# A change to a kernel

A Trainium2 kernel in Tile for eight cores. Each change is traced through the code before it is run; then its result is given, and at the end why.

## The inputs

From the reference program:

~~~python
kernel_name = 'mk_prb_d1_jaxref_r8_5c19c8'
~~~

The reference program's inputs, by name, type and shape, before any split over the cores:

~~~text
L0_attn_x: bfloat16 [2, 1024, 256]
L0_attn_Wq: bfloat16 [16, 256, 16]
L0_attn_bq: bfloat16 [16, 16]
L0_attn_Wk: bfloat16 [16, 256, 16]
L0_attn_bk: bfloat16 [16, 16]
L0_attn_Wv: bfloat16 [16, 256, 16]
L0_attn_bv: bfloat16 [16, 16]
L0_attn_Wo: bfloat16 [256, 256]
L0_attn_bo: bfloat16 [256]
L0_ffn_Wr: bfloat16 [256, 8]
L0_ffn_Wg: bfloat16 [8, 256, 256]
L0_ffn_Wu: bfloat16 [8, 256, 256]
L0_ffn_Wd: bfloat16 [8, 256, 256]
~~~

## The kernel

This version passes the check below.

~~~python
import concourse.bass as bass
import concourse.tile as tile
from concourse import mybir
from concourse.libnrt import PhysicalAddress, get_dma_mask_from_physical, logical_to_physical_core_id
F32, BF16, U32 = mybir.dt.float32, mybir.dt.bfloat16, mybir.dt.uint32
AF, ALU, AX = mybir.ActivationFunctionType, mybir.AluOpType, mybir.AxisListType
POOL = mybir.EngineType.Pool
ORDERED = {POOL, mybir.EngineType.PE, mybir.EngineType.Activation, mybir.EngineType.DVE, mybir.EngineType.SP}
SHIFT = 26.0
EPS = 1e-5
def input_shard_spec():
    grp = ("core_b", "hbm")
    return {
        "L0_attn_x": ("core_a", grp, None),
        "L0_attn_Wq": (grp, None, None),
        "L0_attn_bq": (grp, None),
        "L0_attn_Wk": (grp, None, None),
        "L0_attn_bk": (grp, None),
        "L0_attn_Wv": (grp, None, None),
        "L0_attn_bv": (grp, None),
    }
def bcast(ap, pos, n):
    a = list(ap.ap)
    a.insert(pos, [0, n])
    return bass.AP(tensor=ap.tensor, offset=ap.offset, ap=a)
def peers(arm):
    base = arm.logical - arm.logical % 8
    out = []
    for r in range(8):
        phys = logical_to_physical_core_id(base + r, arm.node_id_4, trn_type="TRN2")
        out.append((PhysicalAddress.from_phys(phys, node_id=arm.node_id_4), phys))
    return arm.logical % 8, out
def split_engines(mask, taken, n):
    mine = [e for e in range(16) if (mask & ~taken) >> e & 1][:n]
    assert len(mine) == n
    return sum(1 << e for e in mine)
def kernel(tc: tile.TileContext, ins: dict, outs: list) -> None:
    nc = tc.nc
    out = outs[0]
    x = ins["L0_attn_x"]
    with (
        tc.tile_pool(name="const", bufs=1) as cp,
        tc.tile_pool(name="work", bufs=2) as wp,
        tc.tile_pool(name="pt", bufs=4) as ptp,
        tc.tile_pool(name="ps_s", bufs=2, space=bass.MemoryType.PSUM) as ps_s,
        tc.tile_pool(name="ps_a", bufs=1, space=bass.MemoryType.PSUM) as ps_a,
        tc.tile_pool(name="ps_m", bufs=2, space=bass.MemoryType.PSUM) as ps_m,
        tc.tile_pool(name="ps_o", bufs=1, space=bass.MemoryType.PSUM) as ps_o,
    ):
        xT = [cp.tile([128, 4, 2, 128], BF16, name=f"xT{c}") for c in range(2)]
        y_rx = [cp.tile([128, 256], BF16, name=f"y_rx{c}") for c in range(2)]
        out_rx = cp.tile([128, 8, 2, 256], BF16, name="out_rx")
        nc.gpsimd.memset(out_rx[:, 0:4].bitcast(U32), 0)
        nc.vector.memset(out_rx[:, 4:8].bitcast(U32), 0)
        with (
            tc.collective(
                replica_groups=[list(range(8))],
                shared_outs=[xT[0][:], xT[1][:], y_rx[0][:], y_rx[1][:], out_rx[:]],
                sems=6,
            ) as cc,
            tc.manual_schedule(engines=ORDERED),
        ):
            body(tc, nc, cc, ins, out, cp, wp, ptp, ps_s, ps_a, ps_m, ps_o, xT, y_rx, out_rx)
def body(tc, nc, cc, ins, out, cp, wp, ptp, ps_s, ps_a, ps_m, ps_o, xT, y_rx, out_rx):
    s_x, s_y, s_o = cc.sems[0:2], cc.sems[2:4], cc.sems[4:6]
    x_sb = cp.tile([128, 2, 256], BF16, name="x_sb")
    nc.sync.dma_start(out=x_sb[:, 0, :], in_=ins["L0_attn_x"][0, 0:128, :])
    nc.scalar.dma_start(out=x_sb[:, 1, :], in_=ins["L0_attn_x"][0, 128:256, :])
    scr = cp.tile([128, 2], F32, name="scr")
    nc.vector.memset(scr[:], 1.0)
    nc.scalar.activation(out=scr[:, 0:1], in_=scr[:, 1:2], func=AF.Sqrt)
    wq = cp.tile([128, 2, 4, 32], BF16, name="wq")
    wk = cp.tile([128, 2, 4, 32], BF16, name="wk")
    wv = cp.tile([128, 2, 4, 16], BF16, name="wv")
    brow = cp.tile([1, 2, 4, 32], BF16, name="brow")
    ident = cp.tile([128, 128], BF16, name="ident")
    ones = cp.tile([128, 128], BF16, name="ones")
    qz = [cp.tile([128, 4, 512], BF16, name=f"qz{c}") for c in range(2)]
    nc.gpsimd.memset(wk[:].bitcast(U32), 0)
    nc.gpsimd.memset(wq[:].bitcast(U32), 0)
    nc.vector.memset(ones[:], 1.0)
    nc.gpsimd.affine_select(out=ident[:], in_=ones[:], pattern=[[1, 128]], compare_op=ALU.is_equal, fill=0.0, base=0, channel_multiplier=-1)
    nc.vector.memset(brow[:].bitcast(U32), 0)
    for c in range(2):
        nc.gpsimd.memset(qz[c][:].bitcast(U32), 0)
    vaug = cp.tile([128, 8, 4, 17], BF16, name="vaug")
    nc.vector.memset(vaug[:, :, :, 16:17], 1.0)
    iota8 = cp.tile([128, 8], F32, name="iota8")
    for e in range(8):
        nc.vector.memset(iota8[:, e:e + 1], float(e))
    nshift = cp.tile([128, 1], F32, name="nshift")
    nc.vector.memset(nshift[:], -SHIFT)
    wg, wu, wd = [], [], []
    wo = cp.tile([128, 2, 256], BF16, name="wo")
    bo = cp.tile([128, 256], BF16, name="bo")
    bv = cp.tile([128, 64], BF16, name="bv")
    wr = cp.tile([128, 2, 8], BF16, name="wr")
    def load_pair(lst, nm, e, gate=None):
        w = cp.tile([128, 4, 256], BF16, name=f"{nm}{e}")
        if gate is not None:
            nc.vector.tensor_copy(w[0:1, 0, 0:1], gate)
        nc.sync.dma_start(out=w[:], in_=ins[f"L0_ffn_{nm}"][e:e + 2, :, :].rearrange("e (k p) n -> p (e k) n", p=128))
        lst.extend([w[:, 0:2, :], w[:, 2:4, :]])
    load_pair(wg, "Wg", 0)
    load_pair(wu, "Wu", 0)
    for k in range(2):
        nc.scalar.dma_start(out=wq[:, k, :, 0:16], in_=ins["L0_attn_Wq"][:, k * 128:(k + 1) * 128, :].rearrange("h p d -> p h d"))
    nc.sync.dma_start(out=wr[:], in_=ins["L0_ffn_Wr"][:, :].rearrange("(k p) e -> p k e", p=128))
    for k in range(2):
        nc.sync.dma_start(out=wk[:, k, :, 0:16], in_=ins["L0_attn_Wk"][:, k * 128:(k + 1) * 128, :].rearrange("h p d -> p h d"))
    nc.sync.dma_start(out=brow[:, 0, :, 0:16], in_=ins["L0_attn_bq"][:, :].rearrange("(one h) d -> one h d", one=1))
    nc.sync.dma_start(out=brow[:, 1, :, 0:16], in_=ins["L0_attn_bk"][:, :].rearrange("(one h) d -> one h d", one=1))
    for k in range(2):
        nc.sync.dma_start(out=wv[:, k, :, :], in_=ins["L0_attn_Wv"][:, k * 128:(k + 1) * 128, :].rearrange("h p d -> p h d"))
    nc.sync.dma_start(out=bv[:], in_=bcast(ins["L0_attn_bv"][:, :].rearrange("h d -> (h d)"), 0, 128))
    stats = cp.tile([128, 2, 6], F32, name="stats")
    mv = cp.tile([128, 2, 2], F32, name="mv")
    rstd = cp.tile([128, 2], F32, name="rstd")
    nmean = cp.tile([128, 2], F32, name="nmean")
    xn = cp.tile([128, 2, 256], BF16, name="xn")
    xmine = cp.tile([128, 2, 2, 128], BF16, name="xmine")
    xr = cp.tile([128, 2, 2, 128], BF16, name="xr")
    def send_x(c):
        for arm in tc.SwitchCoreId([POOL], n=256):
            r, pa = peers(arm)
            me = pa[r][1]
            tr, taken = [], 0
            for g in range(4):
                to, phys = pa[r - r % 4 + g]
                m = split_engines(get_dma_mask_from_physical(me, phys), taken, 4)
                taken |= m
                tr.append(bass.RemoteDMATransfer(dma_engine_mask=m, srcs=[xmine[:, c]], dsts=[bass.Dst(xT[c][:, r % 4, :, :], rid=to.rid, pnc=to.pnc, write_sem=s_x[c].sem)]))
            cc.remote_dma_fused(tr)
    def norm_stats(t):
        nc.vector.bn_stats(stats[:, t, :], x_sb[:, t, :])
        nc.vector.bn_aggr(mv[:, t, :], stats[:, t, :])
        nc.vector.tensor_scalar(out=rstd[:, t:t + 1], in0=mv[:, t, 1:2], scalar1=EPS, scalar2=None, op0=ALU.add)
        nc.scalar.activation(out=rstd[:, t:t + 1], in_=rstd[:, t:t + 1], func=AF.Sqrt)
    def norm_apply(t):
        nc.vector.reciprocal(rstd[:, t:t + 1], rstd[:, t:t + 1])
        nc.vector.tensor_scalar(out=xn[:, t, :], in0=x_sb[:, t, :], scalar1=mv[:, t, 0:1], scalar2=rstd[:, t:t + 1], op0=ALU.subtract, op1=ALU.mult)
    def turn(dst, src, t, copy):
        p = ps_m.tile([128, 2, 128], BF16, tag="m")
        for k in range(2):
            nc.tensor.transpose(p[:, k, :], src[:, t, k * 128:(k + 1) * 128], ident[:])
        copy(dst[:, t], p[:])
    norm_stats(0)
    norm_stats(1)
    norm_apply(0)
    norm_apply(1)
    turn(xmine, xn, 0, nc.vector.tensor_copy)
    send_x(0)
    turn(xmine, xn, 1, nc.vector.tensor_copy)
    send_x(1)
    nc.vector.tensor_scalar(out=nmean[:], in0=mv[:, :, 0], scalar1=-1.0, scalar2=None, op0=ALU.mult)
    nc.scalar.activation(out=scr[:, 0:1], in_=scr[:, 1:2], func=AF.Exp)
    for t in range(2):
        turn(xr, x_sb, t, nc.scalar.copy)
    pl = ps_m.tile([128, 3, 8], F32, tag="m")
    for c in range(2):
        for k in range(2):
            nc.tensor.matmul(pl[:, c, :], lhsT=xr[:, c, k, :], rhs=wr[:, k, :], start=(k == 0), stop=(k == 1))
    for k in range(2):
        nc.tensor.matmul(pl[:, 2, :], lhsT=ones[:], rhs=wr[:, k, :], start=(k == 0), stop=(k == 1))
    pb = ps_o.tile([128, 2], F32, tag="mo")
    for j in range(2):
        nc.tensor.matmul(pb[:, j:j + 1], lhsT=brow[:, j, :, :], rhs=ones[0:1, 0:1], start=True, stop=True)
    cs = cp.tile([128, 8], F32, name="cs")
    nc.vector.tensor_copy(cs[:], pl[:, 2, :])
    bqf = cp.tile([128, 2], F32, name="bqf")
    nc.vector.tensor_copy(bqf[:], pb[:])
    lg = cp.tile([128, 2, 8], F32, name="lg")
    for c in range(2):
        nc.vector.scalar_tensor_tensor(out=lg[:, c, :], in0=cs[:], scalar=nmean[:, c:c + 1], in1=pl[:, c, :], op0=ALU.mult, op1=ALU.add)
    for c in range(2):
        nc.vector.tensor_scalar(out=lg[:, c, :], in0=lg[:, c, :], scalar1=rstd[:, c:c + 1], scalar2=None, op0=ALU.mult)
    top = cp.tile([128, 2, 8], F32, name="top")
    idx = cp.tile([128, 2, 8], U32, name="idx")
    for c in range(2):
        nc.vector.max_with_indices(out_max=top[:, c, :], out_indices=idx[:, c, :], in_=lg[:, c, :])
    idf = cp.tile([128, 2, 2], F32, name="idf")
    wt = cp.tile([128, 2, 2], F32, name="wt")
    nc.vector.tensor_tensor(out=wt[:, :, 1], in0=top[:, :, 1], in1=top[:, :, 0], op=ALU.subtract)
    nc.scalar.activation(out=wt[:, :, 1], in_=wt[:, :, 1], func=AF.Exp)
    nc.vector.tensor_copy(idf[:], idx[:, :, 0:2])
    den = cp.tile([128, 2], F32, name="den")
    nc.vector.tensor_scalar(out=den[:], in0=wt[:, :, 1], scalar1=1.0, scalar2=2.0, op0=ALU.add, op1=ALU.mult)
    nc.vector.reciprocal(wt[:, :, 0], den[:])
    nc.vector.tensor_tensor(out=wt[:, :, 1], in0=wt[:, :, 1], in1=wt[:, :, 0], op=ALU.mult)
    we = cp.tile([128, 2, 8], F32, name="we")
    we2 = cp.tile([128, 2, 8], F32, name="we2")
    web = cp.tile([128, 2, 8], BF16, name="web")
    for c in range(2):
        nc.vector.tensor_scalar(out=we[:, c, :], in0=iota8[:], scalar1=idf[:, c, 0:1], scalar2=wt[:, c, 0:1], op0=ALU.is_equal, op1=ALU.mult)
        nc.vector.tensor_scalar(out=we2[:, c, :], in0=iota8[:], scalar1=idf[:, c, 1:2], scalar2=wt[:, c, 1:2], op0=ALU.is_equal, op1=ALU.mult)
    nc.vector.tensor_tensor(out=web[:], in0=we[:], in1=we2[:], op=ALU.add)
    wb = cp.tile([128, 8, 256], BF16, name="wb")
    def make_wb(q):
        pw = ps_m.tile([128, 2, 256], F32, tag="m")
        for j in range(2):
            for c in range(2):
                nc.tensor.matmul(pw[:, j, c * 128:(c + 1) * 128], lhsT=web[:, c, 2 * q + j:2 * q + j + 1].to_broadcast([128, 128]), rhs=ident[:], start=True, stop=True)
        nc.scalar.copy(wb[:, 2 * q:2 * q + 2, :], pw[:])
    kT = cp.tile([128, 4, 2, 128], BF16, name="kT")
    qT = [cp.tile([128, 512], BF16, name=f"qT{c}") for c in range(2)]
    def do_k(c):
        p = ps_m.tile([128, 512], F32, tag="m")
        for k in range(2):
            nc.tensor.matmul(p[:], lhsT=wk[:, k, :, :], rhs=xT[c][:, :, k, :], start=(k == 0), stop=(k == 1))
        nc.scalar.activation(out=kT[:, :, c, :], in_=p[:].rearrange("p (g t) -> p g t", g=4), func=AF.Identity, bias=bqf[:, 1:2])
    def do_q(c):
        p = ps_m.tile([128, 512], F32, tag="m")
        for k in range(2):
            nc.tensor.matmul(p[:], lhsT=wq[:, k, :, :], rhs=xT[c][:, :, k, :], start=(k == 0), stop=(k == 1))
        nc.vector.tensor_scalar(out=qT[c][:], in0=p[:], scalar1=bqf[:, 0:1], scalar2=None, op0=ALU.add)
    def spread_q(c, hs):
        for h in hs:
            nc.vector.tensor_copy(qz[c][32 * h:32 * h + 32, h, :], qT[c][32 * h:32 * h + 32, :])
    def do_v(c):
        p = ps_m.tile([128, 4, 64], F32, tag="m")
        for g in range(4):
            for k in range(2):
                nc.tensor.matmul(p[:, g, :], lhsT=xT[c][:, g, k, :], rhs=wv[:, k, :, :], start=(k == 0), stop=(k == 1))
        nc.vector.tensor_tensor(out=vaug[:].rearrange("p (g c) h e -> p g c h e", c=2)[:, :, c, :, 0:16], in0=p[:].rearrange("p g (h d) -> p g h d", h=4), in1=bcast(bv[:].rearrange("p (h d) -> p h d", h=4), 1, 4), op=ALU.add)
    mo = ps_o.tile([128, 2, 256], F32, tag="mo")
    state = {"first": True}
    def acc_mo(c, lhsT, rhs):
        nc.tensor.matmul(mo[:, c, :], lhsT=lhsT, rhs=rhs, start=state["first"], stop=True, skip_group_check=True)
        state["first"] = False
    def moe_up(e, m):
        p = ps_m.tile([128, 2, 256], F32, tag="m")
        for k in range(2):
            nc.tensor.matmul(p[:, 0, :], lhsT=wg[e][:, k, m * 128:(m + 1) * 128], rhs=xmine[:, :, k, :], start=(k == 0), stop=(k == 1))
        for k in range(2):
            nc.tensor.matmul(p[:, 1, :], lhsT=wu[e][:, k, m * 128:(m + 1) * 128], rhs=xmine[:, :, k, :], start=(k == 0), stop=(k == 1))
        th = wp.tile([128, 256], BF16, tag="th")
        nc.scalar.activation(out=th[:], in_=p[:, 0, :], func=AF.Tanh, scale=0.5)
        h = wp.tile([128, 256], F32, tag="h")
        nc.vector.scalar_tensor_tensor(out=h[:], in0=th[:], scalar=1.0, in1=p[:, 0, :], op0=ALU.add, op1=ALU.mult)
        a = wp.tile([128, 256], BF16, tag="a")
        nc.vector.scalar_tensor_tensor(out=a[:], in0=h[:], scalar=14.0, in1=p[:, 1, :], op0=ALU.min, op1=ALU.mult)
        aw = wp.tile([128, 256], BF16, tag="aw", bufs=4)
        nc.gpsimd.tensor_tensor(out=aw[:], in0=a[:], in1=wb[:, e, :], op=ALU.mult)
        return aw
    def moe_down(e, m, a):
        for c in range(2):
            acc_mo(c, a[:, c * 128:(c + 1) * 128], wd[e][:, m, :])
    accs = {}
    def scores(c, kb, h0, hs, i0):
        n = 4 - i0
        st = 512 if hs == 2 else n * 128
        s = ps_s.tile([128, hs, st], F32, tag="s")
        for hh in range(hs):
            nc.tensor.matmul(s[:, hh, 0:n * 128], lhsT=kT[:, kb // 2, kb % 2, :], rhs=qz[c][:, h0 + hh, i0 * 128:512], start=True, stop=True)
        p = ptp.tile([128, hs, n * 128], BF16, tag="p")
        nc.scalar.activation(out=p[:], in_=s[:, :, 0:n * 128], func=AF.Exp, bias=nshift[:], scale=0.25)
        if 2 * i0 + c == kb:
            nc.gpsimd.affine_select(out=p[:, :, 0:128], in_=p[:, :, 0:128], pattern=[[0, hs], [1, 128]], compare_op=ALU.is_ge, fill=0.0, base=0, channel_multiplier=-1)
        return p
    def pv(c, kb, h0, hs, i0, p):
        first = c not in accs
        if first:
            accs[c] = ps_a.tile([128, 4, 68], F32, tag="acc", name=f"acc{c}")
        for hh in range(hs):
            h = h0 + hh
            for i in range(4 - i0):
                nc.tensor.matmul(accs[c][:, i0 + i, h * 17:(h + 1) * 17], lhsT=p[:, hh, i * 128:(i + 1) * 128], rhs=vaug[:, kb, h, :], start=first, stop=True, skip_group_check=True)
                first = False
    def send_y(c):
        a4 = accs[c][:].rearrange("p i (h e) -> p (i h) e", e=17)
        rec = wp.tile([128, 16], F32, tag="rec")
        nc.vector.reciprocal(rec[:], a4[:, :, 16])
        y = wp.tile([128, 4, 64], BF16, tag="y")
        nc.vector.tensor_tensor(out=y[:].rearrange("p i (h d) -> p (i h) d", d=16), in0=a4[:, :, 0:16], in1=bcast(rec[:], 2, 16), op=ALU.mult)
        for arm in tc.SwitchCoreId([POOL], n=256):
            r, pa = peers(arm)
            me = pa[r][1]
            g = r % 4
            tr, taken = [], 0
            for i in range(4):
                to, phys = pa[r - g + i]
                m = split_engines(get_dma_mask_from_physical(me, phys), taken, 4)
                taken |= m
                tr.append(bass.RemoteDMATransfer(dma_engine_mask=m, srcs=[y[:, i, :]], dsts=[bass.Dst(y_rx[c][:, 64 * g:64 * g + 64], rid=to.rid, pnc=to.pnc, write_sem=s_y[c].sem)]))
            cc.remote_dma_fused(tr)
    ov = out.rearrange("b (g c p) d -> p (b g) c d", g=4, c=2)
    out_sb = cp.tile([128, 2, 256], BF16, name="out_sb")
    xbo = cp.tile([128, 2, 256], F32, name="xbo")
    def project(c):
        cc.wait_inc(s_y[c], 16, acquire=[y_rx[c][:]])
        p = ps_m.tile([128, 2, 128], BF16, tag="m")
        for k in range(2):
            nc.tensor.transpose(p[:, k, :], y_rx[c][:, k * 128:(k + 1) * 128], ident[:])
        yT = wp.tile([128, 2, 128], BF16, tag="yT")
        nc.vector.tensor_copy(yT[:], p[:])
        for k in range(2):
            acc_mo(c, yT[:, k, :], wo[:, k, :])
    def finish(c):
        nc.vector.tensor_tensor(out=out_sb[:, c, :], in0=mo[:, c, :], in1=xbo[:, c, :], op=ALU.add)
        for arm in tc.SwitchCoreId([POOL], n=256):
            r, pa = peers(arm)
            me = pa[r][1]
            to, phys = pa[0]
            m = split_engines(get_dma_mask_from_physical(me, phys), 0, 8)
            cc.remote_dma_fused([bass.RemoteDMATransfer(dma_engine_mask=m, srcs=[out_sb[:, c, :]], dsts=[bass.Dst(out_rx[:, r, c, :], rid=to.rid, pnc=to.pnc, write_sem=s_o[c].sem)])])
            if r == 0:
                cc.wait_inc(s_o[c], 64, acquire=[out_rx[:]])
        nc.sync.dma_start(out=ov[:, :, c, :], in_=out_rx[:, :, c, :])
    steps = []
    for c in range(2):
        for kb in range(7 + c):
            i0 = max(0, (kb - c + 1) // 2)
            hs = 2 if i0 < 2 else 4
            for h0 in range(0, 4, hs):
                steps.append((c, kb, h0, hs, i0))
    last_e = max(i for i, st in enumerate(steps) if st[0] == 0)
    todo = [(e, m) for e in range(8) for m in range(2)]
    pend = []
    def moe_next(lag=2):
        if todo:
            e, m = todo.pop(0)
            pend.append((e, m, moe_up(e, m)))
        if pend and (len(pend) > lag or not todo):
            moe_down(*pend.pop(0))
    make_wb(0)
    moe_next(9)
    moe_next(9)
    for c in range(2):
        cc.wait_inc(s_x[c], 16, acquire=[xT[c][:]])
        if c == 0:
            do_q(0)
            do_k(0)
            spread_q(0, range(4))
            load_pair(wd, "Wd", 0, gate=xT[0][0:1, 0, 0, 0:1])
            live = [scores(*steps[0])]
            live.append(scores(*steps[1]))
            for e in range(2, 8, 2):
                load_pair(wg, "Wg", e)
                load_pair(wu, "Wu", e)
                load_pair(wd, "Wd", e)
                if e == 4:
                    nc.sync.dma_start(out=bo[:], in_=bcast(ins["L0_attn_bo"][:], 0, 128))
            nc.sync.dma_start(out=wo[:], in_=ins["L0_attn_Wo"][:, :].rearrange("(k p) n -> p k n", p=128))
            make_wb(1)
            do_v(0)
    do_k(1)
    do_v(1)
    n = len(steps)
    n_pieces = len(todo)
    span = n - 3
    for i, st in enumerate(steps):
        if (i + 1) * n_pieces // span > i * n_pieces // span:
            moe_next()
        pv(*st, live[i])
        if i == last_e:
            send_y(0)
        if i + 2 < n:
            live.append(scores(*steps[i + 2]))
        if i in (1, 2):
            make_wb(i + 1)
        if i == 4:
            do_q(1)
        if i in (5, 6):
            spread_q(1, (2 * i - 10, 2 * i - 9))
        if i == last_e - 2:
            nc.gpsimd.tensor_tensor(out=xbo[:], in0=x_sb[:], in1=bcast(bo[:], 1, 2), op=ALU.add)
        if i == last_e + 5:
            project(0)
    while pend:
        moe_next()
    send_y(1)
    finish(0)
    project(1)
    finish(1)
~~~

## The check

Each version is built for the chip and then run in the instruction-level simulator with its race detector on. The run must end, and the outputs must be finite and agree with the reference within bounds. A version can fail by a data race, a semaphore race, a deadlock, NaN or inf, wrong values, a read of memory that it has not written, or a refusal by the build. The simulator fills memory that was never written with NaN and refuses most reads of bytes that still belong to an earlier tile. Tile gives a tile its slot at its first write; tiles of one tag take their slots in the order in which the code first writes them, while other ready work may be reordered; a deadlock over slots is found when the kernel is built.

## Change 1, to the kernel above

~~~diff
--- before.py
+++ after.py
@@ -76,8 +76,8 @@
     ident = cp.tile([128, 128], BF16, name="ident")
     ones = cp.tile([128, 128], BF16, name="ones")
     qz = [cp.tile([128, 4, 512], BF16, name=f"qz{c}") for c in range(2)]
+    nc.gpsimd.memset(wq[:].bitcast(U32), 0)
     nc.gpsimd.memset(wk[:].bitcast(U32), 0)
-    nc.gpsimd.memset(wq[:].bitcast(U32), 0)
     nc.vector.memset(ones[:], 1.0)
     nc.gpsimd.affine_select(out=ident[:], in_=ones[:], pattern=[[1, 128]], compare_op=ALU.is_equal, fill=0.0, base=0, channel_multiplier=-1)
     nc.vector.memset(brow[:].bitcast(U32), 0)
@@ -90,6 +90,8 @@
         nc.vector.memset(iota8[:, e:e + 1], float(e))
     nshift = cp.tile([128, 1], F32, name="nshift")
     nc.vector.memset(nshift[:], -SHIFT)
+    eps = cp.tile([128, 1], F32, name="eps")
+    nc.vector.memset(eps[:], EPS)
     wg, wu, wd = [], [], []
     wo = cp.tile([128, 2, 256], BF16, name="wo")
     bo = cp.tile([128, 256], BF16, name="bo")
@@ -103,9 +105,9 @@
         lst.extend([w[:, 0:2, :], w[:, 2:4, :]])
     load_pair(wg, "Wg", 0)
     load_pair(wu, "Wu", 0)
+    nc.scalar.dma_start(out=wr[:], in_=ins["L0_ffn_Wr"][:, :].rearrange("(k p) e -> p k e", p=128))
     for k in range(2):
         nc.scalar.dma_start(out=wq[:, k, :, 0:16], in_=ins["L0_attn_Wq"][:, k * 128:(k + 1) * 128, :].rearrange("h p d -> p h d"))
-    nc.sync.dma_start(out=wr[:], in_=ins["L0_ffn_Wr"][:, :].rearrange("(k p) e -> p k e", p=128))
     for k in range(2):
         nc.sync.dma_start(out=wk[:, k, :, 0:16], in_=ins["L0_attn_Wk"][:, k * 128:(k + 1) * 128, :].rearrange("h p d -> p h d"))
     nc.sync.dma_start(out=brow[:, 0, :, 0:16], in_=ins["L0_attn_bq"][:, :].rearrange("(one h) d -> one h d", one=1))
@@ -134,8 +136,7 @@
     def norm_stats(t):
         nc.vector.bn_stats(stats[:, t, :], x_sb[:, t, :])
         nc.vector.bn_aggr(mv[:, t, :], stats[:, t, :])
-        nc.vector.tensor_scalar(out=rstd[:, t:t + 1], in0=mv[:, t, 1:2], scalar1=EPS, scalar2=None, op0=ALU.add)
-        nc.scalar.activation(out=rstd[:, t:t + 1], in_=rstd[:, t:t + 1], func=AF.Sqrt)
+        nc.scalar.activation(out=rstd[:, t:t + 1], in_=mv[:, t, 1:2], func=AF.Sqrt, bias=eps[:])
     def norm_apply(t):
         nc.vector.reciprocal(rstd[:, t:t + 1], rstd[:, t:t + 1])
         nc.vector.tensor_scalar(out=xn[:, t, :], in0=x_sb[:, t, :], scalar1=mv[:, t, 0:1], scalar2=rstd[:, t:t + 1], op0=ALU.subtract, op1=ALU.mult)
@@ -144,56 +145,6 @@
         for k in range(2):
             nc.tensor.transpose(p[:, k, :], src[:, t, k * 128:(k + 1) * 128], ident[:])
         copy(dst[:, t], p[:])
-    norm_stats(0)
-    norm_stats(1)
-    norm_apply(0)
-    norm_apply(1)
-    turn(xmine, xn, 0, nc.vector.tensor_copy)
-    send_x(0)
-    turn(xmine, xn, 1, nc.vector.tensor_copy)
-    send_x(1)
-    nc.vector.tensor_scalar(out=nmean[:], in0=mv[:, :, 0], scalar1=-1.0, scalar2=None, op0=ALU.mult)
-    nc.scalar.activation(out=scr[:, 0:1], in_=scr[:, 1:2], func=AF.Exp)
-    for t in range(2):
-        turn(xr, x_sb, t, nc.scalar.copy)
-    pl = ps_m.tile([128, 3, 8], F32, tag="m")
-    for c in range(2):
-        for k in range(2):
-            nc.tensor.matmul(pl[:, c, :], lhsT=xr[:, c, k, :], rhs=wr[:, k, :], start=(k == 0), stop=(k == 1))
-    for k in range(2):
-        nc.tensor.matmul(pl[:, 2, :], lhsT=ones[:], rhs=wr[:, k, :], start=(k == 0), stop=(k == 1))
-    pb = ps_o.tile([128, 2], F32, tag="mo")
-    for j in range(2):
-        nc.tensor.matmul(pb[:, j:j + 1], lhsT=brow[:, j, :, :], rhs=ones[0:1, 0:1], start=True, stop=True)
-    cs = cp.tile([128, 8], F32, name="cs")
-    nc.vector.tensor_copy(cs[:], pl[:, 2, :])
-    bqf = cp.tile([128, 2], F32, name="bqf")
-    nc.vector.tensor_copy(bqf[:], pb[:])
-    lg = cp.tile([128, 2, 8], F32, name="lg")
-    for c in range(2):
-        nc.vector.scalar_tensor_tensor(out=lg[:, c, :], in0=cs[:], scalar=nmean[:, c:c + 1], in1=pl[:, c, :], op0=ALU.mult, op1=ALU.add)
-    for c in range(2):
-        nc.vector.tensor_scalar(out=lg[:, c, :], in0=lg[:, c, :], scalar1=rstd[:, c:c + 1], scalar2=None, op0=ALU.mult)
-    top = cp.tile([128, 2, 8], F32, name="top")
-    idx = cp.tile([128, 2, 8], U32, name="idx")
-    for c in range(2):
-        nc.vector.max_with_indices(out_max=top[:, c, :], out_indices=idx[:, c, :], in_=lg[:, c, :])
-    idf = cp.tile([128, 2, 2], F32, name="idf")
-    wt = cp.tile([128, 2, 2], F32, name="wt")
-    nc.vector.tensor_tensor(out=wt[:, :, 1], in0=top[:, :, 1], in1=top[:, :, 0], op=ALU.subtract)
-    nc.scalar.activation(out=wt[:, :, 1], in_=wt[:, :, 1], func=AF.Exp)
-    nc.vector.tensor_copy(idf[:], idx[:, :, 0:2])
-    den = cp.tile([128, 2], F32, name="den")
-    nc.vector.tensor_scalar(out=den[:], in0=wt[:, :, 1], scalar1=1.0, scalar2=2.0, op0=ALU.add, op1=ALU.mult)
-    nc.vector.reciprocal(wt[:, :, 0], den[:])
-    nc.vector.tensor_tensor(out=wt[:, :, 1], in0=wt[:, :, 1], in1=wt[:, :, 0], op=ALU.mult)
-    we = cp.tile([128, 2, 8], F32, name="we")
-    we2 = cp.tile([128, 2, 8], F32, name="we2")
-    web = cp.tile([128, 2, 8], BF16, name="web")
-    for c in range(2):
-        nc.vector.tensor_scalar(out=we[:, c, :], in0=iota8[:], scalar1=idf[:, c, 0:1], scalar2=wt[:, c, 0:1], op0=ALU.is_equal, op1=ALU.mult)
-        nc.vector.tensor_scalar(out=we2[:, c, :], in0=iota8[:], scalar1=idf[:, c, 1:2], scalar2=wt[:, c, 1:2], op0=ALU.is_equal, op1=ALU.mult)
-    nc.vector.tensor_tensor(out=web[:], in0=we[:], in1=we2[:], op=ALU.add)
     wb = cp.tile([128, 8, 256], BF16, name="wb")
     def make_wb(q):
         pw = ps_m.tile([128, 2, 256], F32, tag="m")
@@ -237,7 +188,7 @@
         nc.scalar.activation(out=th[:], in_=p[:, 0, :], func=AF.Tanh, scale=0.5)
         h = wp.tile([128, 256], F32, tag="h")
         nc.vector.scalar_tensor_tensor(out=h[:], in0=th[:], scalar=1.0, in1=p[:, 0, :], op0=ALU.add, op1=ALU.mult)
-        a = wp.tile([128, 256], BF16, tag="a")
+        a = wp.tile([128, 256], BF16, tag="a", bufs=4)
         nc.vector.scalar_tensor_tensor(out=a[:], in0=h[:], scalar=14.0, in1=p[:, 1, :], op0=ALU.min, op1=ALU.mult)
         aw = wp.tile([128, 256], BF16, tag="aw", bufs=4)
         nc.gpsimd.tensor_tensor(out=aw[:], in0=a[:], in1=wb[:, e, :], op=ALU.mult)
@@ -245,6 +196,66 @@
     def moe_down(e, m, a):
         for c in range(2):
             acc_mo(c, a[:, c * 128:(c + 1) * 128], wd[e][:, m, :])
+    todo = [(e, m) for e in range(8) for m in range(2)]
+    pend = []
+    def moe_next(lag=2):
+        if todo:
+            e, m = todo.pop(0)
+            pend.append((e, m, moe_up(e, m)))
+        if pend and (len(pend) > lag or not todo):
+            moe_down(*pend.pop(0))
+    pl = ps_a.tile([128, 3, 8], F32, tag="acc")
+    norm_stats(0)
+    norm_stats(1)
+    norm_apply(0)
+    norm_apply(1)
+    for t in range(2):
+        turn(xr, x_sb, t, nc.scalar.copy)
+    nc.scalar.activation(out=scr[:, 0:1], in_=rstd[:, 0:1], func=AF.Exp)
+    turn(xmine, xn, 0, nc.vector.tensor_copy)
+    send_x(0)
+    turn(xmine, xn, 1, nc.vector.tensor_copy)
+    send_x(1)
+    for c in range(2):
+        for k in range(2):
+            nc.tensor.matmul(pl[:, c, :], lhsT=xr[:, c, k, :], rhs=wr[:, k, :], start=(k == 0), stop=(k == 1))
+    for k in range(2):
+        nc.tensor.matmul(pl[:, 2, :], lhsT=ones[:], rhs=wr[:, k, :], start=(k == 0), stop=(k == 1))
+    nc.vector.tensor_scalar(out=nmean[:], in0=mv[:, :, 0], scalar1=-1.0, scalar2=None, op0=ALU.mult)
+    cs = cp.tile([128, 8], F32, name="cs")
+    nc.vector.tensor_copy(cs[:], pl[:, 2, :])
+    lg = cp.tile([128, 2, 8], F32, name="lg")
+    for c in range(2):
+        nc.vector.scalar_tensor_tensor(out=lg[:, c, :], in0=cs[:], scalar=nmean[:, c:c + 1], in1=pl[:, c, :], op0=ALU.mult, op1=ALU.add)
+    for c in range(2):
+        nc.vector.tensor_scalar(out=lg[:, c, :], in0=lg[:, c, :], scalar1=rstd[:, c:c + 1], scalar2=None, op0=ALU.mult)
+    top = cp.tile([128, 2, 8], F32, name="top")
+    idx = cp.tile([128, 2, 8], U32, name="idx")
+    for c in range(2):
+        nc.vector.max_with_indices(out_max=top[:, c, :], out_indices=idx[:, c, :], in_=lg[:, c, :])
+    idf = cp.tile([128, 2, 2], F32, name="idf")
+    moe_next(9)
+    wt = cp.tile([128, 2, 2], F32, name="wt")
+    nc.vector.tensor_tensor(out=wt[:, :, 1], in0=top[:, :, 1], in1=top[:, :, 0], op=ALU.subtract)
+    nc.scalar.activation(out=wt[:, :, 1], in_=wt[:, :, 1], func=AF.Exp)
+    nc.vector.tensor_copy(idf[:], idx[:, :, 0:2])
+    den = cp.tile([128, 2], F32, name="den")
+    nc.vector.tensor_scalar(out=den[:], in0=wt[:, :, 1], scalar1=1.0, scalar2=2.0, op0=ALU.add, op1=ALU.mult)
+    nc.vector.reciprocal(wt[:, :, 0], den[:])
+    nc.vector.tensor_tensor(out=wt[:, :, 1], in0=wt[:, :, 1], in1=wt[:, :, 0], op=ALU.mult)
+    moe_next(9)
+    pb = ps_s.tile([128, 2], F32, tag="s")
+    for j in range(2):
+        nc.tensor.matmul(pb[:, j:j + 1], lhsT=brow[:, j, :, :], rhs=ones[0:1, 0:1], start=True, stop=True)
+    bqf = cp.tile([128, 2], F32, name="bqf")
+    nc.vector.tensor_copy(bqf[:], pb[:])
+    we = cp.tile([128, 2, 8], F32, name="we")
+    we2 = cp.tile([128, 2, 8], F32, name="we2")
+    web = cp.tile([128, 2, 8], BF16, name="web")
+    for c in range(2):
+        nc.vector.tensor_scalar(out=we[:, c, :], in0=iota8[:], scalar1=idf[:, c, 0:1], scalar2=wt[:, c, 0:1], op0=ALU.is_equal, op1=ALU.mult)
+        nc.vector.tensor_scalar(out=we2[:, c, :], in0=iota8[:], scalar1=idf[:, c, 1:2], scalar2=wt[:, c, 1:2], op0=ALU.is_equal, op1=ALU.mult)
+    nc.vector.tensor_tensor(out=web[:], in0=we[:], in1=we2[:], op=ALU.add)
     accs = {}
     def scores(c, kb, h0, hs, i0):
         n = 4 - i0
@@ -314,22 +325,11 @@
             for h0 in range(0, 4, hs):
                 steps.append((c, kb, h0, hs, i0))
     last_e = max(i for i, st in enumerate(steps) if st[0] == 0)
-    todo = [(e, m) for e in range(8) for m in range(2)]
-    pend = []
-    def moe_next(lag=2):
-        if todo:
-            e, m = todo.pop(0)
-            pend.append((e, m, moe_up(e, m)))
-        if pend and (len(pend) > lag or not todo):
-            moe_down(*pend.pop(0))
-    make_wb(0)
-    moe_next(9)
-    moe_next(9)
     for c in range(2):
         cc.wait_inc(s_x[c], 16, acquire=[xT[c][:]])
         if c == 0:
+            do_k(0)
             do_q(0)
-            do_k(0)
             spread_q(0, range(4))
             load_pair(wd, "Wd", 0, gate=xT[0][0:1, 0, 0, 0:1])
             live = [scores(*steps[0])]
@@ -341,7 +341,7 @@
                 if e == 4:
                     nc.sync.dma_start(out=bo[:], in_=bcast(ins["L0_attn_bo"][:], 0, 128))
             nc.sync.dma_start(out=wo[:], in_=ins["L0_attn_Wo"][:, :].rearrange("(k p) n -> p k n", p=128))
-            make_wb(1)
+            make_wb(0)
             do_v(0)
     do_k(1)
     do_v(1)
@@ -356,7 +356,7 @@
             send_y(0)
         if i + 2 < n:
             live.append(scores(*steps[i + 2]))
-        if i in (1, 2):
+        if i in (0, 1, 2):
             make_wb(i + 1)
         if i == 4:
             do_q(1)
~~~

### Trace

1. The hunks in order.
 - Hunk 1: the Pool memsets of `wq` and `wk` swap places.
 - Hunk 2: new `eps` [128,1] F32, memset on DVE.
 - Hunk 3: the `wr` load moves from the SP queue to the ACT queue, ahead of `wq`.
 - Hunk 4: `rstd` is now Sqrt of `mv[:, t, 1:2]` with `bias=eps[:]`; the DVE add is gone.
 - Hunk 5: the norm, router and `web` block is removed from its old place.
 - Hunk 6: tag "a" of `wp` gets `bufs=4`.
 - Hunk 7: `todo`, `pend`, `moe_next` and the removed block reappear after `moe_down`. `pl` moves to `ps_a` tag "acc", `pb` to `ps_s` tag "s". Two `moe_next(9)` calls are interleaved with the router math. The `xr` turns come before the `xmine` turns, and the Exp warm-up reads `rstd`.
 - Hunk 8: the old definitions go, as do `make_wb(0)` and the two `moe_next(9)`; `do_k(0)` precedes `do_q(0)`.
 - Hunk 9: `make_wb(1)` after the Wo load becomes `make_wb(0)`.
 - Hunk 10: `if i in (1, 2)` becomes `if i in (0, 1, 2)`.

2. Hunks 1 and 3. Does a DMA into `wq` precede its zeroing? `nc.gpsimd.memset(wq[:].bitcast(U32), 0)` is still written before `nc.scalar.dma_start(out=wq[:, k, :, 0:16]...`, and the overlap is a tracked write after write. `wr` has one writer, and its first readers are the `pl` matmuls. Closed.

3. Hunk 2 and 4. Is `eps` written before use? `nc.vector.memset(eps[:], EPS)` precedes `norm_stats(0)`. The Trainium skill states that ACTIVATE computes func(scale·in + bias), with the bias allowed as a per-partition [128,1] pointer, so the value is sqrt(var + EPS). `mv[:, t, 1:2]` comes from `bn_aggr` just before. `norm_apply` still takes the reciprocal into `rstd`. Equal values; closed.

4. Hunk 7, PSUM space. A "s" slot is [128,2,512] F32 = 4096 bytes, two banks; two slots make 4 banks. `ps_a` holds 4·68·4 = 1088 bytes, one bank; `pl` at 96 bytes fits. `ps_m` 2 banks, `ps_o` 1 bank. Total 8 of 8, as before.

5. Hunk 7, slot order of the moved tiles. `pl` is first written by its matmuls, last read by the `lg` operations; `acc0` takes the one "acc" slot in the first `pv`, after them in the text. Nothing that `pl` waits for comes from `acc0`. `pb` takes a "s" slot, read by the copy to `bqf`, which precedes the first `scores`. `mo` now has the `ps_o` slot alone. No cycle closes. The `pl` groups run one after another in one bank: each `start` clears bits only and earlier finished groups keep their data, which agrees with the Trainium skill's account of the PSUM written bits.

6. Names used before definition? `make_wb` reads `web` and `do_k` reads `bqf` as closure variables; both are assigned before any call of those functions. `moe_up` uses `wg[0]`, `wu[0]` (from `load_pair(wg, "Wg", 0)` and `load_pair(wu, "Wu", 0)`), `xmine` (both turns are written before the first `moe_next(9)`) and `wb` (the `cp.tile` line precedes). The names exist; bytes are another question, taken next.

7. The first `moe_next(9)`, run by hand. `todo.pop(0)` gives (0,0), and `moe_up(0, 0)` is traced here. Its last instruction is `nc.gpsimd.tensor_tensor(out=aw[:], in0=a[:], in1=wb[:, e, :], op=ALU.mult)`, reading `wb[:, 0, :]`. The sole writer of `wb` is `nc.scalar.copy(wb[:, 2 * q:2 * q + 2, :], pw[:])` in `make_wb`. Has any `make_wb` been called by now? Before, `make_wb(0)` stood directly ahead of the two `moe_next(9)`. In the new text that call is deleted, and the first call is the one in the `c == 0` arm, after `wo`'s load. `web` itself, which `make_wb(0)` needs, is not computed until after both `moe_next(9)` calls.

8. Can the reader be delayed until the writer? Dependencies are recorded as each instruction is traced, from the access history, so the Pool read finds no earlier writer of `wb[:, 0, :]` and gets no wait for one. The later ACT copy instead becomes a write after that read. Pool is also in `ORDERED`, so its instruction stays in its written place. The four "a" buffers hold more results back but do not reorder anything. The second call, (0,1), reads the same 256 columns, also before the writer. `wb` is a `bufs=1` const tile with no memset, so its bytes are unwritten. The fault holds on every core and every schedule.

9. What would follow: `aw` for (0,0) and (0,1) would be built from unwritten contents (NaN in the simulator), and would enter `mo` through `moe_down` at loop step i=1. The read itself comes first, though.

10. Hunk 10 with 9, the rest of `wb`. Steps for c=0: kb 0..6 give i0 = 0,1,1,2,2,3,3, so 2+2+2+1+1+1+1 = 10; c=1 gives 8 + 4 = 12; n = 22, span = 19, `n_pieces` = 14. At i=0, 14//19 = 0, no piece. At i=1, 28//19 = 1: piece (1,0), reading `wb[:, 1]`, written by `make_wb(0)`. At i=2, 42//19 = 2: (1,1). At i=3 still 2. At i=4, 70//19 = 3: (2,0), written by `make_wb(1)` at i=0. Halves 4–5 and 6–7 come at i=1 and i=2, well before their pieces. The last pieces read `wb[:, 7]`, written. Only expert 0 is exposed.

11. Other moved places. `do_k(0)` before `do_q(0)`: both need `xT[0]` and `bqf`, besides `wk` for the first and `wq` for the second. The warm-up Exp reads `rstd[:, 0:1]`, written in `norm_apply(0)`, and writes `scr[:, 0:1]` only. `send_x(0)` and `send_x(1)` still follow the turns that write `xmine`. "aw" with 4 buffers holds at most 3 pending: two, then a third at i=1 before `moe_down` frees one. No hang appears.

12. Ranking. One fault is found, and it is certain: Pool reads `wb[:, 0, :]` for (0,0) and (0,1) while `make_wb(0)` is traced only later. Its first form is a read of never-written memory; NaN on the way is the second form, and a refusal at build for a tile with no slot yet is a lesser possibility. The forecast is failure by the unwritten read.

Verdict before the run: it reads memory that it has not written, or goes out of bounds (chance of passing: 3 in 100).

### Result

The version read memory that it had not written, or went out of bounds.

~~~text
concourse.bass_interp.WorkerFailure: Worker process crashed during simulation: 4 (exit code 1), 5 (exit code 1), 7 (exit code 1)
Worker 4 raised RuntimeError: Attempt to read data for sbuf tensor wb_188 (id: 38) accessed memory that's uninitialized
(The other workers' errors are in this exception's `raised`, and on stderr.)
~~~

## Trying a fix

Step 7 found this fault: worker 4's `wb_188` (id 38) is the `wb` tile that `moe_up` multiplies by before `make_wb(0)`; workers 5 and 7 only show exit code 1. The multiply must follow that write, while the up matmuls stay early; `moe_down` is such a place.

~~~diff
--- before.py
+++ after.py
@@ -191,10 +191,10 @@
         a = wp.tile([128, 256], BF16, tag="a", bufs=4)
         nc.vector.scalar_tensor_tensor(out=a[:], in0=h[:], scalar=14.0, in1=p[:, 1, :], op0=ALU.min, op1=ALU.mult)
+        return a
+    def moe_down(e, m, a):
         aw = wp.tile([128, 256], BF16, tag="aw", bufs=4)
         nc.gpsimd.tensor_tensor(out=aw[:], in0=a[:], in1=wb[:, e, :], op=ALU.mult)
-        return aw
-    def moe_down(e, m, a):
         for c in range(2):
-            acc_mo(c, a[:, c * 128:(c + 1) * 128], wd[e][:, m, :])
+            acc_mo(c, aw[:, c * 128:(c + 1) * 128], wd[e][:, m, :])
     todo = [(e, m) for e in range(8) for m in range(2)]
     pend = []
~~~

The first `moe_down` comes at loop step i=1, after `make_wb(0)` and `make_wb(1)`; later experts' weights are also written first. At most three `a` tiles are pending against four buffers, and each `aw` is used at once, so no slot cycle forms. No tile grows. The remaining risk is a second fault that the early stop hid in the moved router block or the new PSUM tags; steps 4, 5 and 11 argue against one. Chance of passing: 90 in 100.

The patched version passed the check.

The pass confirms that the multiply may stand in `moe_down`, after `make_wb(0)`, and that the early stop hid no second fault; the patched version was not run on a chip. It cures the fault and leaves both early `moe_next(9)` calls in place. It also changes the written order for every expert: each Pool multiply used to be issued up to two pieces ahead of its down matmuls, and now stands directly before them.

## Why change 1 failed

Tile records dependencies in the written order, so a read traced before the sole writer of its bytes waits for nothing, and the later write waits for the read instead. Before the change, `make_wb(0)` stood directly ahead of the two early calls and protected them.

A chip would be harmed: by the code, stale SBUF bytes would replace the gate weights for expert 0 and reach `mo`. That was not run.

The trace in hindsight. Steps 7 and 8 decided it and hold. The result settles step 12's ranking: the build gave a program, and the unwritten read was met before any reported NaN. Rechecked: 1088 bytes for `acc`, 4+1+2+1 = 8 banks, 22 steps, span 19, 14 pieces, and pieces first at i = 1 and 2, then i = 4.

Step 9 is partly false: it puts both tiles into `mo` at i=1, but each `moe_next` pops one, so (0,0) enters at i=1 and (0,1) at i=2; the verdict does not rest on this. Step 12's "a refusal at build for a tile with no slot yet" was a guess and did not happen. The pass of the patched version agrees with step 12 that one fault was there to find.

To carry over. When a block of calls moves ahead of a helper that fills a table, open each moved function and check, for every operand that it reads, that the writers of those bytes have already been called in program order; Tile adds no wait for a writer traced later.
